# A change to a kernel

A Trainium2 kernel in raw Bass. Each change is traced through the code before it is run; then its result is given, and at the end why.

## The inputs

From the reference program:

~~~python
kernel_name = 'mk_rec_standalone_d1_rec_r8_3a40f9'
~~~

The reference program's inputs, by name, type and shape:

~~~text
r_items: int32 [1024, 50]
r_alias_inputs: int32 [1024, 50]
L0_rec_item_emb: float32 [37501, 128]
L0_rec_adj_values: float32 [450000]
L0_rec_Wq: float32 [128, 128]
L0_rec_bq: float32 [128]
L0_rec_Wk: float32 [128, 128]
L0_rec_bk: float32 [128]
L0_rec_Wv: float32 [128, 128]
L0_rec_bv: float32 [128]
L0_rec_inputs: int32 [256, 50]
L0_rec_adj_indices: int32 [2, 450000]
~~~

## The kernel

This version passes the check below. Parts that the changes do not touch are left out, as marked.

~~~python
from contextlib import ExitStack
import concourse.bass as bass
from concourse import mybir
F32 = mybir.dt.float32
BF16 = mybir.dt.bfloat16
I32 = mybir.dt.int32
ALU = mybir.AluOpType
ACT = mybir.ActivationFunctionType
AX = mybir.AxisListType
P = 128
N_NODES = 37501
DIM = 128
N_EDGES = 450000
SESSIONS = 1024
LENGTH = 50
EPS = 1e-12
W_K = 12.0
LAYERS = 2
BIN_NODES = 256
BINS = -(-N_NODES // BIN_NODES)
BLOCKS = BINS * BIN_NODES // P
TABLE_ROWS = BLOCKS * P
TABLE_WORDS = BLOCKS * DIM
GROUP = 3
QUARTER_COLS = 2 * GROUP
BODY_COLS = 4 * QUARTER_COLS
SORT_TURNS = -(-N_EDGES // (P * BODY_COLS))
COLS = SORT_TURNS * BODY_COLS
RECORD = 4
HIGHS = (BINS - 1) // 16 + 1
LOWS = 16
COUNT_COLS = 8
COUNT_CHUNK = COLS // 7
COUNT_GROUPS = COUNT_CHUNK // COUNT_COLS
QUARTER = 8
BODY_TILES = 4 * QUARTER
MOST_TILES = (COLS * P + BINS * (P - 1)) // P
TURNS = -(-MOST_TILES // BODY_TILES)
TILES = TURNS * BODY_TILES
TILE_COLS = -(-TILES // P)
EMB_BLOCKS = 3
EMB_TURNS = BLOCKS // EMB_BLOCKS
NORM_BLOCKS = 7
NORM_CHUNKS = BLOCKS // NORM_BLOCKS
SESSION_GROUPS = SESSIONS // P
PART = 10
PARTS = LENGTH // PART
SCORE_COLS = 1024
SCORE_SLOTS = 3
TURN_COLS = SCORE_SLOTS * SCORE_COLS
SCORE_TURNS = N_NODES // TURN_COLS
SCORE_TAIL = N_NODES - TURN_COLS * SCORE_TURNS
SUM_AFTER = {0: 0, 1: 1, 2: 2, 4: 3}
MEET = 6
EXP_TURN = 9
MIX_TURN = 10
assert MIX_TURN + 2 == SCORE_TURNS
assert COUNT_CHUNK * 7 == COLS and COUNT_GROUPS * COUNT_COLS == COUNT_CHUNK
assert EMB_TURNS * EMB_BLOCKS == BLOCKS and EMB_TURNS < TURNS
assert NORM_CHUNKS * NORM_BLOCKS == BLOCKS and NORM_CHUNKS % 2 == 0
assert SCORE_TAIL <= SCORE_COLS and HIGHS * COUNT_COLS <= P and TILE_COLS * P >= TILES
def each_turn(engine, count):
    def run(body):
        body(0)
        with engine.Fori(1, count) as i:
            body(i)
    return run
def held(engine, value):
    return value if isinstance(value, int) else engine.to_reg(value)
def wait_past(engine, semaphore, value):
    if not (isinstance(value, int) and value <= 0):
        engine.wait_ge(semaphore, value)
def bass_graph_session_scores(
    nc, emb, edge_src, edge_dst, edge_val, items, alias, wq_t, bq, wk, bk, wv_t, bv, scores
):
    sorted_edges = nc.dram_tensor("sorted_edges", [P * TILES, RECORD], I32, kind="Internal").ap()
    h1_table = nc.dram_tensor("h1_table", [TABLE_ROWS, DIM], F32, kind="Internal").ap()
    g_table = nc.dram_tensor("g_table", [TABLE_ROWS, DIM], F32, kind="Internal").ap()
    tile_places = nc.dram_tensor("tile_places", [P, TILE_COLS], I32, kind="Internal").ap()
    sorted_v = sorted_edges.rearrange("(p t) w -> p (t w)", p=P)
    emb_v = emb.rearrange("(j p) d -> p j d", p=P)
    h1_v = h1_table.rearrange("(j p) d -> p j d", p=P)
    g_v = g_table.rearrange("(j p) d -> p j d", p=P)
    ctx = ExitStack()
    with ctx:
        def sb(name, shape, dt):
            return ctx.enter_context(nc.sbuf_tensor(name, shape, dt))
        def sem(name):
            return ctx.enter_context(nc.semaphore(name))
        table = sb("table", [P, TABLE_WORDS], F32)
        table_b = table[:, :].rearrange("p (j d) -> p j d", d=DIM)
        work = sb("work", [P, 8192], F32)
        side = sb("side", [P, 4096], F32)
        def in_table(k, dt=F32, cols=COLS):
            return table[:, k * COLS:k * COLS + cols].bitcast(dt)
# ... lines 96 to 102 left out
        at = 8 * COLS + GROUP + 1
# ... lines 104 to 117 left out
        rows = work[:, 0:4096].rearrange("p (s d) -> p s d", d=DIM)
        places = work[:, 4096:8192].rearrange("p (s n) -> p s n", n=BIN_NODES)
        tile_place = side[0:1, 0:P * TILE_COLS].bitcast(I32)
        emb_part = side[:, P * TILE_COLS:P * TILE_COLS + EMB_BLOCKS * DIM].rearrange("p (j d) -> p j d", d=DIM)
        NW = NORM_BLOCKS * DIM
        squares = [side[:, k * NW:(k + 1) * NW].rearrange("p (j d) -> p j d", d=DIM) for k in range(2)]
        normed = [side[:, (2 + k) * NW:(3 + k) * NW].rearrange("p (j d) -> p j d", d=DIM) for k in range(2)]
        row_scale = work[:, (PARTS + 1) * PART * DIM:(PARTS + 1) * PART * DIM + BLOCKS]
        out_stage = [side[:, k * SCORE_COLS:(k + 1) * SCORE_COLS] for k in range(SCORE_SLOTS)]
        sess_sum, part_sum, turned, q_t, select = (
            side[:, TURN_COLS + k * P:TURN_COLS + (k + 1) * P] for k in range(5))
        def seq_part(parity, x):
            at = (parity if x == 0 else x + 1) * PART * DIM
            return work[:, at:at + PART * DIM].rearrange("p (l d) -> p l d", d=DIM)
# ... lines 132 to 135 left out
        before, ones_b, zeros_b = (patterns[:, 592 + 64 * k:656 + 64 * k].bitcast(BF16) for k in range(3))
# ... lines 137 to 145 left out
        ident = sb("ident", [P, P], F32)
# ... lines 147 to 164 left out
        staged = [sb(f"staged{q}", [P, QUARTER_COLS, RECORD], I32) for q in range(4)]
        edges = [sb(f"edges{q}", [P, QUARTER * RECORD], I32) for q in range(4)]
        S = SESSION_GROUPS * LENGTH
        items_f, alias_f, picked, match = (
            work[:, 4096 + k * S:4096 + (k + 1) * S] for k in range(4))
        items_i, alias_i = (work[:, 4096 + k * S:4096 + (k + 1) * S].bitcast(I32) for k in range(4, 6))
        picked_i = sb("picked_i", [P, S + 2 * LENGTH], I32)
        group_items = [sb(f"group_items{k}", [P, LENGTH], I32) for k in range(2)]
        small = TURN_COLS + 5 * P
        spare = (PARTS + 1) * PART * DIM + BLOCKS
        assert spare + P <= 8192
        select_t = [side[:, small:small + P], work[:, spare:spare + P]]
        att, prob = side[:, small + 128:small + 178], side[:, small + 178:small + 228]
        qk = side[:, small + 228:small + 229 + DIM]
        tiny = sb("tiny", [P, 8], F32)
        banks = ctx.enter_context(nc.psum_tensor("banks", [P, 8, 512], F32))
        GB = GROUP * BINS
# ... lines 182 to 185 left out
        def product_ps(q, k):
            return banks[:, 4 * (q % 2) + k // 2, 256 * (k % 2):256 * (k % 2) + 256]
        def pair(k):
            return banks[:, 2 * k:2 * k + 2, :].rearrange("p b n -> p (b n)")
# ... lines 190 to 218 left out
        products = [[sem(f"products{y}{q}") for q in range(4)] for y in range(LAYERS)]
        folded = [[sem(f"folded{y}{q}") for q in range(4)] for y in range(LAYERS)]
        folds = [sem(f"folds{y}") for y in range(LAYERS)]
        h1_written = sem("h1_written")
        items_picked = sem("items_picked")
        pick_step = sem("pick_step")
        emb_in = sem("emb_in")
        emb_added = sem("emb_added")
        g_written = sem("g_written")
        squared = [sem(f"squared{k}") for k in range(2)]
        summed = [sem(f"summed{k}") for k in range(2)]
        rooted = sem("rooted")
        norm_step = sem("norm_step")
        normalized = [sem(f"normalized{k}") for k in range(2)]
        g_turned = [sem(f"g_turned{k}") for k in range(2)]
        g_placed = [sem(f"g_placed{k}") for k in range(2)]
        numbers_split = sem("numbers_split")
        numbers_turned = sem("numbers_turned")
        edges_masked = sem("edges_masked")
# ... lines 238 to 262 left out
        def uses_before(k, g, i):
            return g * (SCORE_TURNS + (k == 0)) + i
        def all_groups(engine, scores_of):
            @each_turn(engine, (SESSION_GROUPS - 2) // 2)
            def _(i):
                for parity in range(2):
                    scores_of(i * 2 + parity, parity, True)
            scores_of(SESSION_GROUPS - 2, 0, True)
            scores_of(SESSION_GROUPS - 1, 1, False)
        block = ctx.enter_context(nc.Block())
        @block.sync
        def _(sp):
# ... lines 275 to 279 left out
            sp.dma_start(wk_sb[:, DIM:DIM + 1], bk).then_inc(weights_loaded, 16)
            sp.dma_start(wv_sb[:, :], wv_t).then_inc(weights_loaded, 16)
            sp.dma_start(bq_sb[:, :], bq).then_inc(weights_loaded, 16)
            sp.dma_start(bv_sb[:, :], bv).then_inc(weights_loaded, 16)
            sp.wait_ge(constants_made, 1)
            for k in range(5):
                width = TILES * RECORD // 5
                sp.dma_start(sorted_v[:, k * width:(k + 1) * width],
                             work[:, 0:width].bitcast(I32)).then_inc(h1_written, 16)
            sp.wait_ge(places_computed, 1)
            sp.dma_start(tile_places, tile_off[:, :]).then_inc(places_saved, 16)
            sp.wait_ge(places_saved, 16)
# ... lines 292 to 294 left out
            def load_edges(y, i):
                rows_before = held(sp, i * (16 * QUARTER))
                for q in range(4):
                    sp.wait_ge(scattered[3], 16 * QUARTER_COLS * SORT_TURNS)
                    wait_past(sp, gathered[y][q], rows_before)
                    wait_past(sp, weights_made[y][q], i)
                    sp.dma_start(edges[q][:, :], sorted_v[:, bass.ds(
                        i * (BODY_TILES * RECORD) + q * QUARTER * RECORD, QUARTER * RECORD)]
                    ).then_inc(edges_in[y][q], 16)
            @each_turn(sp, TURNS)
            def _(i):
                load_edges(0, i)
            for q in range(4):
                sp.wait_ge(products[0][q], TURNS)
            sp.dma_start(items_i.rearrange("p (g l) -> p g l", l=LENGTH),
                         items.rearrange("(g p) l -> p g l", p=P)).then_inc(items_loaded, 16)
            sp.dma_start(alias_i.rearrange("p (g l) -> p g l", l=LENGTH),
                         alias.rearrange("(g p) l -> p g l", p=P)).then_inc(items_loaded, 16)
            sp.wait_ge(folded[0][3], TURNS)
            sp.dma_start(h1_v, table_b).then_inc(h1_written, 16)
            sp.wait_ge(gathered[0][3], 16 * QUARTER * TURNS)
            @each_turn(sp, EMB_TURNS)
            def _(i):
                load_edges(1, i)
                wait_past(sp, emb_added, i)
                sp.dma_start(emb_part, emb_v[:, bass.ds(i * EMB_BLOCKS, EMB_BLOCKS), :]).then_inc(emb_in, 16)
            with sp.Fori(EMB_TURNS, TURNS) as i:
                load_edges(1, i)
            sp.wait_ge(folded[1][3], TURNS)
            sp.dma_start(g_v, table_b).then_inc(g_written, 16)
            @each_turn(sp, SESSION_GROUPS)
            def _(g):
                @each_turn(sp, SCORE_TURNS)
                def _(i):
                    for k in range(SCORE_SLOTS):
                        sp.wait_ge(taken[k], uses_before(k, g, i) + 1)
                        sp.dma_start(scores[bass.ds(g * P, P), bass.ds(i * TURN_COLS + k * SCORE_COLS, SCORE_COLS)],
                                     out_stage[k]).then_inc(stored[k], 16)
                sp.wait_ge(taken[0], uses_before(0, g, SCORE_TURNS) + 1)
                sp.dma_start(scores[bass.ds(g * P, P), TURN_COLS * SCORE_TURNS:N_NODES],
                             out_stage[0][:, 0:SCORE_TAIL]).then_inc(stored[0], 16)
# ... lines 336 to 338 left out
        def _(pool):
            pool.iota(row_i, [[1, BIN_NODES]], base=0, channel_multiplier=0).then_inc(patterns_made, 1)
            pool.iota(part_i[:, :], [[0, 1]], base=0, channel_multiplier=1).then_inc(patterns_made, 1)
            pool.iota(tile_i, [[1, TILE_COLS]], base=0, channel_multiplier=TILE_COLS).then_inc(patterns_made, 1)
            pool.iota(col8_i, [[0, LOWS], [1, COUNT_COLS]], base=0, channel_multiplier=0).then_inc(patterns_made, 1)
            pool.wait_ge(edges_loaded, 32)
            fixed = side[:, 0:COLS].bitcast(I32)
            pool.wait_ge(numbers_turned, 1)
            pool.tensor_scalar(fixed, src, 0.0, float(N_NODES), ALU.is_lt, ALU.mult).then_inc(pool_step, 1)
            pool.wait_ge(pool_step, 1)
            pool.tensor_tensor(src, src, fixed, ALU.add).then_inc(pool_step, 1)
            pool.wait_ge(pool_step, 2)
            pool.tensor_scalar(src, src, 0.0, float(N_NODES - 1), ALU.max, ALU.min).then_inc(edges_masked, 1)
            @each_turn(pool, SORT_TURNS)
            def _(i):
                turn = held(pool, i + 1)
                for q in range(4):
                    pool.wait_ge(h1_written, 16 * 5)
                    pool.wait_ge(target_ready[q], turn)
                    pool.wait_ge(staged_ready[q], turn)
                    for c in range(QUARTER_COLS):
                        pool.indirect_dma_start(
                            sorted_edges, bass.IndirectOffsetOnAxis(target[q][:, c:c + 1], 0),
                            staged[q][:, c, :], None,
                        ).then_inc(scattered[q], 16)
            def gather_rows(y, source):
                @each_turn(pool, TURNS)
                def _(i):
                    edges_so_far = held(pool, (i + 1) * 16)
                    for q in range(4):
                        pool.wait_ge(h1_written, 16 * (5 + y))
                        pool.wait_ge(edges_in[y][q], edges_so_far)
                        wait_past(pool, products[y][q], i)
                        for t in range(QUARTER):
                            pool.indirect_dma_start(
                                rows[:, q * QUARTER + t, :], None, source,
                                bass.IndirectOffsetOnAxis(edges[q][:, t * RECORD:t * RECORD + 1], 0),
                            ).then_inc(gathered[y][q], 16)
            gather_rows(0, emb)
            gather_rows(1, h1_table)
            @each_turn(pool, SESSION_GROUPS // 2)
            def _(i):
                for parity in range(2):
                    g = i * 2 + parity
                    groups = held(pool, g + 1)
                    mixed = [held(pool, g * PARTS - PARTS + (x + 1 if x else 0)) for x in range(PARTS)]
                    for x in range(PARTS):
                        pool.wait_ge(g_written, 16)
                        pool.wait_ge(indices_ready, groups)
                        wait_past(pool, seq_mixed, mixed[x])
                        for l in range(PART):
                            pool.indirect_dma_start(
                                seq_part(parity, x)[:, l, :], None, g_table,
                                bass.IndirectOffsetOnAxis(group_items[parity][:, x * PART + l:x * PART + l + 1], 0),
                            ).then_inc(body_in[x - 1] if x else head_in[parity], 16)
        @block.tensor
        def _(pe):
            pe.wait_ge(constants_made, 3)
            HC, LC = HIGHS * COUNT_COLS, LOWS * COUNT_COLS
# ... lines 398 to 405 left out
            def _(i):
                count(0, i * 2 + 1)
                count(1, i * 2 + 2)
# ... lines 409 to 414 left out
            def _(i):
                for c in range(8):
                    k = c % 2
                    pe.wait_ge(in_bin_made, i * 8 + c + 1)
                    wait_past(pe, rank_taken, i * 8 + c - 1)
                    o = in_bin[k]
                    pe.matmul(rank_ps[k], before, o, start=True, stop=False, skip_group_check=True)
                    pe.matmul(rank_ps[k][:, 1:3, :], ones_b,
                              o[:, 0:1, :].to_broadcast([P, 2, BINS]), start=False, stop=False, skip_group_check=True)
                    pe.matmul(rank_ps[k][:, 2:3, :], ones_b, o[:, 1:2, :], start=False, stop=True, skip_group_check=True)
                    for x in range(GROUP):
                        last = pe.matmul(total_ps[k], ones_b, o[:, x, :], start=(x == 0), stop=(x == GROUP - 1))
                    last.then_inc(ranked_by_pe, 1)
            def layer(y):
                @each_turn(pe, TURNS)
                def _(i):
                    for q in range(4):
                        pe.wait_ge(gathered[y][q], (i + 1) * (16 * QUARTER))
                        pe.wait_ge(weights_made[y][q], i + 1)
                        wait_past(pe, folded[y][(q + 2) % 4], i + (q >= 2))
                        for t in range(QUARTER):
                            for h in range(2):
                                last = pe.matmul(
                                    product_ps(q, t)[:, h * DIM:(h + 1) * DIM],
                                    places[:, (q % 2) * QUARTER + t, h * P:(h + 1) * P],
                                    rows[:, q * QUARTER + t, :], start=True, stop=True)
                        last.then_inc(products[y][q], 1)
            layer(0)
            layer(1)
            pe.wait_ge(folded[1][3], TURNS)
            @each_turn(pe, NORM_CHUNKS // 2)
            def _(i):
                for k in range(2):
                    pe.wait_ge(normalized[k], i + 1)
                    wait_past(pe, g_placed[k], i)
                    for j in range(NORM_BLOCKS):
                        last = pe.transpose(banks[:, 2 * k + j // 4, (j % 4) * P:(j % 4 + 1) * P],
                                            normed[k][:, j, :], ident[:, :])
                    last.then_inc(g_turned[k], 1)
            pe.wait_ge(weights_loaded, 16 * 6)
            for k in range(2):
                pe.wait_ge(g_placed[k], NORM_CHUNKS // 2)
            def turn_sum(g):
                pe.wait_ge(sess_summed, g + 1)
                pe.transpose(sess_t_ps, sess_sum, ident[:, :]).then_inc(sess_turned, 1)
            def make_q(g):
                pe.wait_ge(sess_placed, g + 1)
                pe.matmul(q_ps, wq_sb[:, :], turned, start=True, stop=True).then_inc(q_made, 1)
            def make_qk(g):
                pe.wait_ge(q_biased, g + 1)
                pe.matmul(qk_ps, q_t, wk_sb[:, :], start=True, stop=True).then_inc(qk_made, 1)
# ... lines 466 to 472 left out
            def make_emb(g):
                pe.wait_ge(mix_placed, g + 1)
                pe.matmul(emb_ps, turned, wv_sb[:, :], start=True, stop=False)
                pe.matmul(emb_ps, ones_f[0:1, :], bv_sb[:, :], start=False, stop=True).then_inc(emb_made, 1)
            def turn_select(g):
                pe.wait_ge(selected, g + 1)
                pe.transpose(select_ps, select, ident[:, :]).then_inc(select_turned, 1)
# ... lines 480 to 486 left out
            def slot(k, g, parity, i):
                score(k, g, parity, i, i * TURN_COLS + k * SCORE_COLS, SCORE_COLS)
# ... lines 489 to 491 left out
                def _(i):
                    for k in range(SCORE_SLOTS):
                        slot(k, g, parity, i)
# ... lines 495 to 526 left out
        def _(act):
# ... lines 528 to 539 left out
            def _(i):
                for q in range(4):
                    wait_past(act, scattered[q], i * (16 * QUARTER_COLS))
                    cols = bass.ds(i * BODY_COLS + q * QUARTER_COLS, QUARTER_COLS)
                    act.copy(staged[q][:, :, 0], src[:, cols])
                    act.copy(staged[q][:, :, 1].bitcast(F32), near[:, cols])
                    act.copy(staged[q][:, :, 2].bitcast(F32), val[:, cols]).then_inc(staged_ready[q], 1)
            def group_indices(g, k):
                act.copy(group_items[k][:, :], picked_i[:, bass.ds(g * LENGTH, LENGTH)]).then_inc(indices_ready, 1)
            act.wait_ge(items_picked, 2)
            group_indices(0, 0)
            group_indices(1, 1)
            act.wait_ge(folded[1][3], TURNS)
            @each_turn(act, NORM_CHUNKS // 2)
            def _(i):
                for k in range(2):
                    wait_past(act, summed[k], i)
                    blocks = bass.ds(i * (2 * NORM_BLOCKS) + k * NORM_BLOCKS, NORM_BLOCKS)
                    act.activation(squares[k], table_b[:, blocks, :], ACT.Square).then_inc(squared[k], 1)
            for k in range(2):
                act.wait_ge(summed[k], NORM_CHUNKS // 2)
            act.activation(row_scale, row_scale, ACT.Sqrt).then_inc(rooted, 1)
            act.wait_ge(g_written, 16)
            @each_turn(act, NORM_CHUNKS // 2)
            def _(i):
                for k in range(2):
                    act.wait_ge(g_turned[k], i + 1)
                    at = i * (2 * NORM_BLOCKS * P) + k * NORM_BLOCKS * P
                    act.copy(table[:, bass.ds(at, NW)], pair(k)[:, 0:NW]).then_inc(g_placed[k], 1)
            def bias_q(g):
                act.wait_ge(q_made, g + 1)
                act.activation(q_t, q_ps, ACT.Identity, bias=bq_sb[:, :]).then_inc(q_biased, 1)
            def exponentials(g, parity):
                act.wait_ge(att_made, g + 1)
                act.activation(prob, att, ACT.Exp, bias=tiny[:, 0:1], scale=float(DIM) ** -0.5,
                               accum_out=tiny[:, 1:2]).then_inc(exp_made, 1)
                group_indices(g + 2, parity)
            def emb_norms(g):
                act.wait_ge(emb_made, g + 1)
                act.activation(q_t, emb_ps, ACT.Square, accum_out=tiny[:, 3:4]).then_inc(emb_squared, 1)
                act.wait_ge(emb_squared, g + 1)
                act.activation(tiny[:, 4:5], tiny[:, 3:4], ACT.Sqrt).then_inc(emb_rooted, 1)
            def take(k, g, i, width):
                act.wait_ge(scored[k], uses_before(k, g, i) + 1)
                wait_past(act, stored[k], uses_before(k, g, i) * 16)
                act.copy(out_stage[k][:, 0:width], pair(k)[:, 0:width]).then_inc(taken[k], 1)
            def scores_of(g, parity, more):
                @each_turn(act, MEET)
                def _(i):
                    take(0, g, i, SCORE_COLS)
                    take(2, g, i, SCORE_COLS)
# ... lines 591 to 611 left out
        def _(dve):
            steps = [0]
            def done(instruction):
                steps[0] += 1
                instruction.then_inc(dve_step, 1)
                dve.wait_ge(dve_step, steps[0])
# ... lines 618 to 646 left out
            def highs_lows(k, col):
                for h in range(HIGHS):
                    dve.tensor_scalar(is_high[k][:, h, :], high[:, bass.ds(col, COUNT_CHUNK)], float(h), None,
                                      ALU.is_equal)
                for l in range(LOWS):
                    last = dve.tensor_scalar(is_low[k][:, l, :], low[:, bass.ds(col, COUNT_CHUNK)], float(l), None,
                                             ALU.is_equal)
                last.then_inc(highs_lows_made, 1)
            dve.wait_ge(numbers_turned, 2)
            highs_lows(0, 0)
            dve.wait_ge(h1_written, 16 * 5)
            @each_turn(dve, 3)
            def _(i):
                wait_past(dve, counted, i * 2)
                highs_lows(1, i * (2 * COUNT_CHUNK) + COUNT_CHUNK)
                dve.wait_ge(counted, i * 2 + 1)
                highs_lows(0, i * (2 * COUNT_CHUNK) + 2 * COUNT_CHUNK)
# ... lines 664 to 668 left out
            HC = HIGHS * COUNT_COLS
# ... lines 670 to 684 left out
            def one_hot(k, col):
                for x in range(GROUP):
                    last = dve.tensor_scalar(in_bin[k][:, x, :], row_b, bin_of[:, bass.ds(col + x, 1)], None,
                                             ALU.is_equal)
                last.then_inc(in_bin_made, 1)
# ... lines 690 to 692 left out
            def _(i):
                for c in range(8):
                    k, q = c % 2, c // 2
                    one_hot(1 - k, i * BODY_COLS + (c + 1) * GROUP)
                    dve.wait_ge(ranked_by_pe, i * 8 + c + 1)
                    wait_past(dve, base_moved, i * 8 + c)
                    dve.tensor_tensor(ranked[k], rank_ps[k], base[:, None, :].to_broadcast([P, GROUP, BINS]),
                                      ALU.add).then_inc(rank_step, 1)
                    dve.wait_ge(rank_step, (i * 8 + c) * 2 + 1)
                    dve.tensor_tensor(base, base, total_ps[k], ALU.add).then_inc(base_moved, 1)
                    dve.tensor_tensor(ranked[k], ranked[k], in_bin[k], ALU.mult).then_inc(rank_step, 1)
                    dve.wait_ge(rank_step, (i * 8 + c) * 2 + 2)
                    with nc.allow_low_precision(reason="positions are whole numbers below 2**24"):
                        dve.tensor_reduce(pos[q][:, k * GROUP:(k + 1) * GROUP], ranked[k], AX.X,
                                          ALU.add).then_inc(rank_taken, 1)
                    if k == 1:
                        dve.wait_ge(rank_taken, i * 8 + c + 1)
                        dve.tensor_scalar(slot_of[:, :], pos[q][:, :], P - 1, None, ALU.bitwise_and).then_inc(pick_step, 1)
                        dve.tensor_scalar(tile_of[:, :], pos[q][:, :], 7, None, ALU.logical_shift_right).then_inc(pick_step, 1)
                        dve.wait_ge(pick_step, (i * 4 + q) * 2 + 2)
                        wait_past(dve, scattered[q], i * (16 * QUARTER_COLS))
                        dve.scalar_tensor_tensor(out=target[q][:, :], in0=slot_of[:, :], scalar=float(TILES),
                                                 in1=tile_of[:, :], op0=ALU.mult, op1=ALU.add).then_inc(target_ready[q], 1)
# ... lines 716 to 724 left out
            def weights(q, t):
                e = edges[q][:, t * RECORD:(t + 1) * RECORD].bitcast(F32)
                return dve.tensor_scalar(places[:, (q % 2) * QUARTER + t, :], row_f, e[:, 1:2], e[:, 2:3],
                                         ALU.is_equal, ALU.mult)
            def layer(y):
                def fold(i, q, ahead):
                    dve.wait_ge(products[y][q], i + 1)
                    q2 = (q + 2) % 4
                    if ahead:
                        dve.wait_ge(edges_in[y][q2], (i + 1 + (q >= 2)) * 16)
                    _, off = nc.values_load_multi_w_load_instructions(
                        tile_place[0:1, bass.ds(i * BODY_TILES + q * QUARTER, QUARTER)], engines=[dve.engine],
                        min_val=0, max_val=TABLE_WORDS - BIN_NODES,
                        skip_runtime_bounds_check_because="the places are computed on the chip, one of BINS")
                    for t in range(QUARTER):
                        into = table[:, bass.ds(off[t], 2 * DIM)]
                        if t:
                            wait_past(dve, folds[y], (i * 4 + q) * (QUARTER - 1) + t)
                        else:
                            wait_past(dve, folded[y][(q + 3) % 4], i + (q > 0))
                        dve.tensor_tensor(into, into, product_ps(q, t), ALU.add).then_inc(
                            folds[y] if t < QUARTER - 1 else folded[y][q], 1)
                        if ahead:
                            made = weights(q2, t)
                    if ahead:
                        made.then_inc(weights_made[y][q2], 1)
                for q in range(2):
                    dve.wait_ge(edges_in[y][q], 16)
                    for t in range(QUARTER):
                        made = weights(q, t)
                    made.then_inc(weights_made[y][q], 1)
                @each_turn(dve, TURNS - 1 if y == 0 else EMB_TURNS)
                def _(i):
                    for q in range(4):
                        fold(i, q, True)
                    if y:
                        dve.wait_ge(emb_in, (i + 1) * 16)
                        dve.wait_ge(folded[y][3], i + 1)
                        part = table_b[:, bass.ds(i * EMB_BLOCKS, EMB_BLOCKS), :]
                        dve.tensor_tensor(part, part, emb_part, ALU.add).then_inc(emb_added, 1)
                        dve.wait_ge(emb_added, i + 1)
                if y:
                    with dve.Fori(EMB_TURNS, TURNS - 1) as i:
                        for q in range(4):
                            fold(i, q, True)
                for q in range(4):
                    fold(TURNS - 1, q, q < 2)
            layer(0)
            dve.wait_ge(items_loaded, 32)
            dve.wait_ge(gathered[0][3], 16 * QUARTER * TURNS)
            for x, n, y in ((items_i, N_NODES, items_f), (alias_i, LENGTH, alias_f)):
                done(dve.tensor_scalar(y, x, 0.0, float(n), ALU.is_lt, ALU.mult))
# ... lines 777 to 784 left out
            def _(j):
                dve.wait_ge(pick_step, j * 2 + picks)
                dve.scalar_tensor_tensor(
                    out=match_g, in0=alias_g, scalar=row_f[:, bass.ds(j, 1)],
                    in1=items_g[:, :, bass.ds(j, 1)].to_broadcast([P, SESSION_GROUPS, LENGTH]),
                    op0=ALU.is_equal, op1=ALU.mult).then_inc(pick_step, 1)
                dve.wait_ge(pick_step, j * 2 + picks + 1)
                dve.tensor_tensor(picked, picked, match, ALU.add).then_inc(pick_step, 1)
            dve.wait_ge(pick_step, picks + 2 * LENGTH)
            dve.memset(picked_i[:, S:S + 2 * LENGTH], 0).then_inc(items_picked, 1)
            dve.tensor_copy(picked_i[:, 0:S], picked).then_inc(items_picked, 1)
            dve.wait_ge(h1_written, 16 * 6)
            dve.wait_ge(items_picked, 2)
            layer(1)
            @each_turn(dve, NORM_CHUNKS // 2)
            def _(i):
                for k in range(2):
                    dve.wait_ge(squared[k], i + 1)
                    dve.tensor_reduce(row_scale[:, bass.ds(i * (2 * NORM_BLOCKS) + k * NORM_BLOCKS, NORM_BLOCKS)],
                                      squares[k], AX.X, ALU.add).then_inc(summed[k], 1)
            dve.wait_ge(rooted, 1)
            dve.tensor_scalar(row_scale, row_scale, EPS * (LAYERS + 1), None, ALU.max).then_inc(norm_step, 1)
            dve.wait_ge(norm_step, 1)
            dve.reciprocal(row_scale, row_scale).then_inc(norm_step, 1)
            dve.wait_ge(norm_step, 2)
            @each_turn(dve, NORM_CHUNKS // 2)
            def _(i):
                for k in range(2):
                    wait_past(dve, g_turned[k], i)
                    blocks = bass.ds(i * (2 * NORM_BLOCKS) + k * NORM_BLOCKS, NORM_BLOCKS)
                    dve.tensor_tensor(normed[k], table_b[:, blocks, :],
                                      row_scale[:, blocks][:, :, None].to_broadcast([P, NORM_BLOCKS, DIM]),
                                      ALU.mult).then_inc(normalized[k], 1)
            for k in range(2):
                dve.wait_ge(g_turned[k], NORM_CHUNKS // 2)
            ATT_STEPS = 3 * PARTS + 2 * (PARTS - 1) + 7
            def steps_of(g):
                n = [0]
                def step(instruction):
                    n[0] += 1
                    instruction.then_inc(att_step, 1)
                    dve.wait_ge(att_step, g * ATT_STEPS + n[0])
                return step, n
# ... lines 828 to 872 left out
            def take(g, i):
                dve.wait_ge(scored[1], uses_before(1, g, i) + 1)
                wait_past(dve, stored[1], uses_before(1, g, i) * 16)
                dve.tensor_copy(out_stage[1], pair(1)).then_inc(taken[1], 1)
# ... lines 877 to 890 left out
def kernel(**inputs):
# ... lines 892 to 894 left out
    def flat(x):
        return np.ascontiguousarray(x)
    emb = np.zeros((TABLE_ROWS, DIM), np.float32)
# ... lines 898 to 903 left out
    val[:N_EDGES] = inputs["L0_rec_adj_values"]
    arrays = {
        "emb": emb,
        "edge_src": flat(edges[1].reshape(P, COLS)),
        "edge_dst": flat(edges[0].reshape(P, COLS)),
        "edge_val": val.reshape(P, COLS),
        "items": flat(inputs["r_items"]),
# ... lines 911 to 920 left out
    args = [nc.dram_tensor(k, v.shape, mybir.dt.from_np(v.dtype), kind="ExternalInput").ap()
            for k, v in named.items()]
    args.append(nc.dram_tensor("out_scores", [SESSIONS, N_NODES], F32, kind="ExternalOutput").ap())
# ... lines 924 to 927 left out
~~~

## The check

Each version is built for the chip and then run in the instruction-level simulator with its race detector on. The run must end, and the outputs must be finite and agree with the reference within bounds. A version can fail by a data race, a semaphore race, a deadlock, NaN or inf, wrong values, a read of memory that it has not written, or a refusal by the build. The simulator fills memory that was never written with NaN and refuses most reads of bytes that still belong to an earlier tile. The race detector takes semaphore waits and drains, with what follows from them, as order. Queue order serves between TensorE's matmuls and transposes, except in the row-tile case below; on another engine it does not order a compute instruction's write after an earlier compute instruction's read, whatever the distance. It also counts as data races, when nothing orders them, two engines on one PSUM bank and 32-partition quadrant, reads included; two matmuls from different row tiles of one tiling mode into one bank and quadrant; and two Pool instructions in which different Q7 cores both read or both write the same 16 partitions, the cores being counted from each operand's start partition. A wait on an engine's compute instruction covers its earlier compute instructions. Most reads of SBUF or PSUM bytes last written under another tensor's name are refused, padding included.

## Change 1, to the kernel above

~~~diff
--- before.py
+++ after.py
@@ -42,6 +42,8 @@
 EMB_TURNS = BLOCKS // EMB_BLOCKS
 NORM_BLOCKS = 7
 NORM_CHUNKS = BLOCKS // NORM_BLOCKS
+ROW_STAGES = 6
+ROW_TURNS = NORM_CHUNKS // ROW_STAGES
 SESSION_GROUPS = SESSIONS // P
 PART = 10
 PARTS = LENGTH // PART
@@ -57,7 +59,7 @@
 assert MIX_TURN + 2 == SCORE_TURNS
 assert COUNT_CHUNK * 7 == COLS and COUNT_GROUPS * COUNT_COLS == COUNT_CHUNK
 assert EMB_TURNS * EMB_BLOCKS == BLOCKS and EMB_TURNS < TURNS
-assert NORM_CHUNKS * NORM_BLOCKS == BLOCKS and NORM_CHUNKS % 2 == 0
+assert NORM_CHUNKS * NORM_BLOCKS == BLOCKS and NORM_CHUNKS % 2 == 0 and ROW_TURNS * ROW_STAGES == NORM_CHUNKS
 assert SCORE_TAIL <= SCORE_COLS and HIGHS * COUNT_COLS <= P and TILE_COLS * P >= TILES
 def each_turn(engine, count):
     def run(body):
@@ -71,14 +73,13 @@
     if not (isinstance(value, int) and value <= 0):
         engine.wait_ge(semaphore, value)
 def bass_graph_session_scores(
-    nc, emb, edge_src, edge_dst, edge_val, items, alias, wq_t, bq, wk, bk, wv_t, bv, scores
+    nc, emb, emb_t, edge_src, edge_dst, edge_val, items, alias, wq_t, bq, wk, bk, wv_t, bv, scores
 ):
     sorted_edges = nc.dram_tensor("sorted_edges", [P * TILES, RECORD], I32, kind="Internal").ap()
     h1_table = nc.dram_tensor("h1_table", [TABLE_ROWS, DIM], F32, kind="Internal").ap()
     g_table = nc.dram_tensor("g_table", [TABLE_ROWS, DIM], F32, kind="Internal").ap()
     tile_places = nc.dram_tensor("tile_places", [P, TILE_COLS], I32, kind="Internal").ap()
     sorted_v = sorted_edges.rearrange("(p t) w -> p (t w)", p=P)
-    emb_v = emb.rearrange("(j p) d -> p j d", p=P)
     h1_v = h1_table.rearrange("(j p) d -> p j d", p=P)
     g_v = g_table.rearrange("(j p) d -> p j d", p=P)
     ctx = ExitStack()
@@ -88,7 +89,6 @@
         def sem(name):
             return ctx.enter_context(nc.semaphore(name))
         table = sb("table", [P, TABLE_WORDS], F32)
-        table_b = table[:, :].rearrange("p (j d) -> p j d", d=DIM)
         work = sb("work", [P, 8192], F32)
         side = sb("side", [P, 4096], F32)
         def in_table(k, dt=F32, cols=COLS):
@@ -118,11 +118,12 @@
         rows = work[:, 0:4096].rearrange("p (s d) -> p s d", d=DIM)
         places = work[:, 4096:8192].rearrange("p (s n) -> p s n", n=BIN_NODES)
         tile_place = side[0:1, 0:P * TILE_COLS].bitcast(I32)
-        emb_part = side[:, P * TILE_COLS:P * TILE_COLS + EMB_BLOCKS * DIM].rearrange("p (j d) -> p j d", d=DIM)
-        NW = NORM_BLOCKS * DIM
-        squares = [side[:, k * NW:(k + 1) * NW].rearrange("p (j d) -> p j d", d=DIM) for k in range(2)]
-        normed = [side[:, (2 + k) * NW:(3 + k) * NW].rearrange("p (j d) -> p j d", d=DIM) for k in range(2)]
-        row_scale = work[:, (PARTS + 1) * PART * DIM:(PARTS + 1) * PART * DIM + BLOCKS]
+        EW = EMB_BLOCKS * P
+        emb_part = side[:, P * TILE_COLS:P * TILE_COLS + EW]
+        NW = NORM_BLOCKS * P
+        row_stage = [work[:, k * NW:(k + 1) * NW] for k in range(ROW_STAGES)]
+        squares = [side[:, k * NW:(k + 1) * NW] for k in range(2)]
+        row_scale = side[:, 2 * NW:2 * NW + BLOCKS]
         out_stage = [side[:, k * SCORE_COLS:(k + 1) * SCORE_COLS] for k in range(SCORE_SLOTS)]
         sess_sum, part_sum, turned, q_t, select = (
             side[:, TURN_COLS + k * P:TURN_COLS + (k + 1) * P] for k in range(5))
@@ -165,13 +166,15 @@
         staged = [sb(f"staged{q}", [P, QUARTER_COLS, RECORD], I32) for q in range(4)]
         edges = [sb(f"edges{q}", [P, QUARTER * RECORD], I32) for q in range(4)]
         S = SESSION_GROUPS * LENGTH
+        PICK_AT = ROW_STAGES * NW
+        assert PICK_AT + 6 * S <= 8192
         items_f, alias_f, picked, match = (
-            work[:, 4096 + k * S:4096 + (k + 1) * S] for k in range(4))
-        items_i, alias_i = (work[:, 4096 + k * S:4096 + (k + 1) * S].bitcast(I32) for k in range(4, 6))
+            work[:, PICK_AT + k * S:PICK_AT + (k + 1) * S] for k in range(4))
+        items_i, alias_i = (work[:, PICK_AT + k * S:PICK_AT + (k + 1) * S].bitcast(I32) for k in range(4, 6))
         picked_i = sb("picked_i", [P, S + 2 * LENGTH], I32)
         group_items = [sb(f"group_items{k}", [P, LENGTH], I32) for k in range(2)]
         small = TURN_COLS + 5 * P
-        spare = (PARTS + 1) * PART * DIM + BLOCKS
+        spare = (PARTS + 1) * PART * DIM
         assert spare + P <= 8192
         select_t = [side[:, small:small + P], work[:, spare:spare + P]]
         att, prob = side[:, small + 128:small + 178], side[:, small + 178:small + 228]
@@ -219,19 +222,20 @@
         products = [[sem(f"products{y}{q}") for q in range(4)] for y in range(LAYERS)]
         folded = [[sem(f"folded{y}{q}") for q in range(4)] for y in range(LAYERS)]
         folds = [sem(f"folds{y}") for y in range(LAYERS)]
-        h1_written = sem("h1_written")
+        edges_cleared = sem("edges_cleared")
+        rows_turned = [sem(f"rows_turned{k}") for k in range(ROW_STAGES)]
+        rows_staged = [sem(f"rows_staged{k}") for k in range(ROW_STAGES)]
+        rows_saved = [sem(f"rows_saved{k}") for k in range(ROW_STAGES)]
         items_picked = sem("items_picked")
         pick_step = sem("pick_step")
         emb_in = sem("emb_in")
         emb_added = sem("emb_added")
-        g_written = sem("g_written")
         squared = [sem(f"squared{k}") for k in range(2)]
         summed = [sem(f"summed{k}") for k in range(2)]
         rooted = sem("rooted")
         norm_step = sem("norm_step")
-        normalized = [sem(f"normalized{k}") for k in range(2)]
-        g_turned = [sem(f"g_turned{k}") for k in range(2)]
-        g_placed = [sem(f"g_placed{k}") for k in range(2)]
+        scale_turned = [sem(f"scale_turned{k}") for k in range(3)]
+        normalized = [sem(f"normalized{k}") for k in range(3)]
         numbers_split = sem("numbers_split")
         numbers_turned = sem("numbers_turned")
         edges_masked = sem("edges_masked")
@@ -285,7 +289,7 @@
             for k in range(5):
                 width = TILES * RECORD // 5
                 sp.dma_start(sorted_v[:, k * width:(k + 1) * width],
-                             work[:, 0:width].bitcast(I32)).then_inc(h1_written, 16)
+                             work[:, 0:width].bitcast(I32)).then_inc(edges_cleared, 16)
             sp.wait_ge(places_computed, 1)
             sp.dma_start(tile_places, tile_off[:, :]).then_inc(places_saved, 16)
             sp.wait_ge(places_saved, 16)
@@ -310,18 +314,23 @@
                          items.rearrange("(g p) l -> p g l", p=P)).then_inc(items_loaded, 16)
             sp.dma_start(alias_i.rearrange("p (g l) -> p g l", l=LENGTH),
                          alias.rearrange("(g p) l -> p g l", p=P)).then_inc(items_loaded, 16)
-            sp.wait_ge(folded[0][3], TURNS)
-            sp.dma_start(h1_v, table_b).then_inc(h1_written, 16)
+            def save_rows(y, into):
+                @each_turn(sp, ROW_TURNS)
+                def _(i):
+                    for k in range(ROW_STAGES):
+                        sp.wait_ge(rows_staged[k], i + (y * ROW_TURNS + 1))
+                        sp.dma_start(into[:, bass.ds(i * (ROW_STAGES * NORM_BLOCKS) + k * NORM_BLOCKS, NORM_BLOCKS), :],
+                                     row_stage[k].rearrange("p (j d) -> p j d", d=DIM)).then_inc(rows_saved[k], 16)
+            save_rows(0, h1_v)
             sp.wait_ge(gathered[0][3], 16 * QUARTER * TURNS)
             @each_turn(sp, EMB_TURNS)
             def _(i):
                 load_edges(1, i)
                 wait_past(sp, emb_added, i)
-                sp.dma_start(emb_part, emb_v[:, bass.ds(i * EMB_BLOCKS, EMB_BLOCKS), :]).then_inc(emb_in, 16)
+                sp.dma_start(emb_part, emb_t[:, bass.ds(i * EW, EW)]).then_inc(emb_in, 16)
             with sp.Fori(EMB_TURNS, TURNS) as i:
                 load_edges(1, i)
-            sp.wait_ge(folded[1][3], TURNS)
-            sp.dma_start(g_v, table_b).then_inc(g_written, 16)
+            save_rows(1, g_v)
             @each_turn(sp, SESSION_GROUPS)
             def _(g):
                 @each_turn(sp, SCORE_TURNS)
@@ -353,7 +362,7 @@
             def _(i):
                 turn = held(pool, i + 1)
                 for q in range(4):
-                    pool.wait_ge(h1_written, 16 * 5)
+                    pool.wait_ge(edges_cleared, 16 * 5)
                     pool.wait_ge(target_ready[q], turn)
                     pool.wait_ge(staged_ready[q], turn)
                     for c in range(QUARTER_COLS):
@@ -366,7 +375,6 @@
                 def _(i):
                     edges_so_far = held(pool, (i + 1) * 16)
                     for q in range(4):
-                        pool.wait_ge(h1_written, 16 * (5 + y))
                         pool.wait_ge(edges_in[y][q], edges_so_far)
                         wait_past(pool, products[y][q], i)
                         for t in range(QUARTER):
@@ -375,6 +383,8 @@
                                 bass.IndirectOffsetOnAxis(edges[q][:, t * RECORD:t * RECORD + 1], 0),
                             ).then_inc(gathered[y][q], 16)
             gather_rows(0, emb)
+            for k in range(ROW_STAGES):
+                pool.wait_ge(rows_saved[k], 16 * ROW_TURNS)
             gather_rows(1, h1_table)
             @each_turn(pool, SESSION_GROUPS // 2)
             def _(i):
@@ -383,7 +393,8 @@
                     groups = held(pool, g + 1)
                     mixed = [held(pool, g * PARTS - PARTS + (x + 1 if x else 0)) for x in range(PARTS)]
                     for x in range(PARTS):
-                        pool.wait_ge(g_written, 16)
+                        for k in range(ROW_STAGES):
+                            pool.wait_ge(rows_saved[k], 2 * 16 * ROW_TURNS)
                         pool.wait_ge(indices_ready, groups)
                         wait_past(pool, seq_mixed, mixed[x])
                         for l in range(PART):
@@ -433,27 +444,44 @@
                         pe.wait_ge(weights_made[y][q], i + 1)
                         wait_past(pe, folded[y][(q + 2) % 4], i + (q >= 2))
                         for t in range(QUARTER):
-                            for h in range(2):
-                                last = pe.matmul(
-                                    product_ps(q, t)[:, h * DIM:(h + 1) * DIM],
-                                    places[:, (q % 2) * QUARTER + t, h * P:(h + 1) * P],
-                                    rows[:, q * QUARTER + t, :], start=True, stop=True)
+                            last = pe.matmul(product_ps(q, t), rows[:, q * QUARTER + t, :],
+                                             places[:, (q % 2) * QUARTER + t, :], start=True, stop=True)
                         last.then_inc(products[y][q], 1)
+            def turn_rows(y):
+                pe.wait_ge(folded[y][3], TURNS)
+                for i in range(ROW_TURNS):
+                    for k in range(ROW_STAGES):
+                        if k < 3:
+                            wait_past(pe, rows_staged[k + 3], i + y * ROW_TURNS)
+                        else:
+                            pe.wait_ge(rows_staged[k - 3], i + (y * ROW_TURNS + 1))
+                        before_it = i * ROW_STAGES + k - 3
+                        if y == 1 and before_it >= 0:
+                            pe.wait_ge(squared[before_it % 2], before_it // 2 + 1)
+                        for j in range(NORM_BLOCKS):
+                            at = i * (ROW_STAGES * NW) + k * NW + j * P
+                            last = pe.transpose(banks[:, 2 * (k % 3) + j // 4, (j % 4) * P:(j % 4 + 1) * P],
+                                                table[:, at:at + P], ident[:, :])
+                        last.then_inc(rows_turned[k], 1)
+                for k in range(ROW_STAGES):
+                    pe.wait_ge(rows_staged[k], (y + 1) * ROW_TURNS)
             layer(0)
+            turn_rows(0)
             layer(1)
-            pe.wait_ge(folded[1][3], TURNS)
-            @each_turn(pe, NORM_CHUNKS // 2)
-            def _(i):
-                for k in range(2):
-                    pe.wait_ge(normalized[k], i + 1)
-                    wait_past(pe, g_placed[k], i)
-                    for j in range(NORM_BLOCKS):
-                        last = pe.transpose(banks[:, 2 * k + j // 4, (j % 4) * P:(j % 4 + 1) * P],
-                                            normed[k][:, j, :], ident[:, :])
-                    last.then_inc(g_turned[k], 1)
+            turn_rows(1)
+            for k in range(2):
+                pe.wait_ge(squared[k], NORM_CHUNKS // 2)
+            pe.wait_ge(norm_step, 2)
+            for c in range(NORM_CHUNKS):
+                wait_past(pe, normalized[c % 3], c // 3)
+                for j in range(NORM_BLOCKS):
+                    b = c * NORM_BLOCKS + j
+                    last = pe.transpose(banks[:, 2 * (c % 3) + j // 4, (j % 4) * P:(j % 4 + 1) * P],
+                                        row_scale[:, b:b + 1].to_broadcast([P, P]), ident[:, :])
+                last.then_inc(scale_turned[c % 3], 1)
             pe.wait_ge(weights_loaded, 16 * 6)
-            for k in range(2):
-                pe.wait_ge(g_placed[k], NORM_CHUNKS // 2)
+            for k in range(3):
+                pe.wait_ge(normalized[k], NORM_CHUNKS // 3)
             def turn_sum(g):
                 pe.wait_ge(sess_summed, g + 1)
                 pe.transpose(sess_t_ps, sess_sum, ident[:, :]).then_inc(sess_turned, 1)
@@ -544,28 +572,27 @@
                     act.copy(staged[q][:, :, 0], src[:, cols])
                     act.copy(staged[q][:, :, 1].bitcast(F32), near[:, cols])
                     act.copy(staged[q][:, :, 2].bitcast(F32), val[:, cols]).then_inc(staged_ready[q], 1)
+            def stage_rows(y):
+                @each_turn(act, ROW_TURNS)
+                def _(i):
+                    for k in range(0, ROW_STAGES, 1 if y else 2):
+                        act.wait_ge(rows_turned[k], i + (y * ROW_TURNS + 1))
+                        if k % 2 == 0:
+                            wait_past(act, rows_saved[k], i * 16 + y * (16 * ROW_TURNS))
+                            act.copy(row_stage[k], pair(k % 3)[:, 0:NW]).then_inc(rows_staged[k], 1)
+                        if y:
+                            wait_past(act, summed[k % 2], i * (ROW_STAGES // 2) + k // 2)
+                            act.activation(squares[k % 2], pair(k % 3)[:, 0:NW], ACT.Square).then_inc(squared[k % 2], 1)
+            stage_rows(0)
             def group_indices(g, k):
                 act.copy(group_items[k][:, :], picked_i[:, bass.ds(g * LENGTH, LENGTH)]).then_inc(indices_ready, 1)
             act.wait_ge(items_picked, 2)
             group_indices(0, 0)
             group_indices(1, 1)
-            act.wait_ge(folded[1][3], TURNS)
-            @each_turn(act, NORM_CHUNKS // 2)
-            def _(i):
-                for k in range(2):
-                    wait_past(act, summed[k], i)
-                    blocks = bass.ds(i * (2 * NORM_BLOCKS) + k * NORM_BLOCKS, NORM_BLOCKS)
-                    act.activation(squares[k], table_b[:, blocks, :], ACT.Square).then_inc(squared[k], 1)
+            stage_rows(1)
             for k in range(2):
                 act.wait_ge(summed[k], NORM_CHUNKS // 2)
             act.activation(row_scale, row_scale, ACT.Sqrt).then_inc(rooted, 1)
-            act.wait_ge(g_written, 16)
-            @each_turn(act, NORM_CHUNKS // 2)
-            def _(i):
-                for k in range(2):
-                    act.wait_ge(g_turned[k], i + 1)
-                    at = i * (2 * NORM_BLOCKS * P) + k * NORM_BLOCKS * P
-                    act.copy(table[:, bass.ds(at, NW)], pair(k)[:, 0:NW]).then_inc(g_placed[k], 1)
             def bias_q(g):
                 act.wait_ge(q_made, g + 1)
                 act.activation(q_t, q_ps, ACT.Identity, bias=bq_sb[:, :]).then_inc(q_biased, 1)
@@ -654,7 +681,7 @@
                 last.then_inc(highs_lows_made, 1)
             dve.wait_ge(numbers_turned, 2)
             highs_lows(0, 0)
-            dve.wait_ge(h1_written, 16 * 5)
+            dve.wait_ge(edges_cleared, 16 * 5)
             @each_turn(dve, 3)
             def _(i):
                 wait_past(dve, counted, i * 2)
@@ -760,7 +787,7 @@
                     if y:
                         dve.wait_ge(emb_in, (i + 1) * 16)
                         dve.wait_ge(folded[y][3], i + 1)
-                        part = table_b[:, bass.ds(i * EMB_BLOCKS, EMB_BLOCKS), :]
+                        part = table[:, bass.ds(i * EW, EW)]
                         dve.tensor_tensor(part, part, emb_part, ALU.add).then_inc(emb_added, 1)
                         dve.wait_ge(emb_added, i + 1)
                 if y:
@@ -769,7 +796,21 @@
                             fold(i, q, True)
                 for q in range(4):
                     fold(TURNS - 1, q, q < 2)
+            def stage_rows(y):
+                @each_turn(dve, ROW_TURNS)
+                def _(i):
+                    for k in range(ROW_STAGES):
+                        if k % 2:
+                            dve.wait_ge(rows_turned[k], i + (y * ROW_TURNS + 1))
+                            wait_past(dve, rows_saved[k], i * 16 + y * (16 * ROW_TURNS))
+                            dve.tensor_copy(row_stage[k], pair(k % 3)[:, 0:NW]).then_inc(rows_staged[k], 1)
+                        if y:
+                            dve.wait_ge(squared[k % 2], i * (ROW_STAGES // 2) + (k // 2 + 1))
+                            blocks = bass.ds(i * (ROW_STAGES * NORM_BLOCKS) + k * NORM_BLOCKS, NORM_BLOCKS)
+                            dve.tensor_reduce(row_scale[:, blocks], squares[k % 2].rearrange("p (j d) -> p j d", d=DIM),
+                                              AX.X, ALU.add).then_inc(summed[k % 2], 1)
             layer(0)
+            stage_rows(0)
             dve.wait_ge(items_loaded, 32)
             dve.wait_ge(gathered[0][3], 16 * QUARTER * TURNS)
             for x, n, y in ((items_i, N_NODES, items_f), (alias_i, LENGTH, alias_f)):
@@ -793,30 +834,23 @@
             dve.wait_ge(pick_step, picks + 2 * LENGTH)
             dve.memset(picked_i[:, S:S + 2 * LENGTH], 0).then_inc(items_picked, 1)
             dve.tensor_copy(picked_i[:, 0:S], picked).then_inc(items_picked, 1)
-            dve.wait_ge(h1_written, 16 * 6)
+            for k in range(ROW_STAGES):
+                dve.wait_ge(rows_saved[k], 16 * ROW_TURNS)
             dve.wait_ge(items_picked, 2)
             layer(1)
-            @each_turn(dve, NORM_CHUNKS // 2)
-            def _(i):
-                for k in range(2):
-                    dve.wait_ge(squared[k], i + 1)
-                    dve.tensor_reduce(row_scale[:, bass.ds(i * (2 * NORM_BLOCKS) + k * NORM_BLOCKS, NORM_BLOCKS)],
-                                      squares[k], AX.X, ALU.add).then_inc(summed[k], 1)
+            stage_rows(1)
             dve.wait_ge(rooted, 1)
             dve.tensor_scalar(row_scale, row_scale, EPS * (LAYERS + 1), None, ALU.max).then_inc(norm_step, 1)
             dve.wait_ge(norm_step, 1)
             dve.reciprocal(row_scale, row_scale).then_inc(norm_step, 1)
-            dve.wait_ge(norm_step, 2)
-            @each_turn(dve, NORM_CHUNKS // 2)
-            def _(i):
-                for k in range(2):
-                    wait_past(dve, g_turned[k], i)
-                    blocks = bass.ds(i * (2 * NORM_BLOCKS) + k * NORM_BLOCKS, NORM_BLOCKS)
-                    dve.tensor_tensor(normed[k], table_b[:, blocks, :],
-                                      row_scale[:, blocks][:, :, None].to_broadcast([P, NORM_BLOCKS, DIM]),
-                                      ALU.mult).then_inc(normalized[k], 1)
-            for k in range(2):
-                dve.wait_ge(g_turned[k], NORM_CHUNKS // 2)
+            @each_turn(dve, NORM_CHUNKS // 3)
+            def _(i):
+                for k in range(3):
+                    dve.wait_ge(scale_turned[k], i + 1)
+                    part = table[:, bass.ds(i * (3 * NW) + k * NW, NW)]
+                    dve.tensor_tensor(part, part, pair(k)[:, 0:NW], ALU.mult).then_inc(normalized[k], 1)
+            for k in range(3):
+                dve.wait_ge(normalized[k], NORM_CHUNKS // 3)
             ATT_STEPS = 3 * PARTS + 2 * (PARTS - 1) + 7
             def steps_of(g):
                 n = [0]
@@ -904,6 +938,7 @@
     val[:N_EDGES] = inputs["L0_rec_adj_values"]
     arrays = {
         "emb": emb,
+        "emb_t": flat(emb.T),
         "edge_src": flat(edges[1].reshape(P, COLS)),
         "edge_dst": flat(edges[0].reshape(P, COLS)),
         "edge_val": val.reshape(P, COLS),
~~~

### Trace

1. Hunks in order.
- Constants: `ROW_STAGES = 6`, `ROW_TURNS`.
- New DRAM input `emb_t`; `emb_v` and `table_b` go.
- `emb_part` and `squares` become flat. `row_stage` is six slices of `work`. `row_scale` moves to `side`. The pick buffers move to `PICK_AT`, and `spare` moves.
- Semaphores: `h1_written`, `g_written`, `g_turned` and `g_placed` go; `edges_cleared`, `rows_turned/staged/saved[6]` and `scale_turned[3]` come; `normalized` grows to 3.
- SP: `save_rows` replaces the two whole-table stores; `emb_t` is loaded.
- Pool: waits move to `rows_saved`.
- PE: the layer matmul swaps operands; `turn_rows` and the scale transposes are added.
- ACT: `stage_rows` is added; the squares now read PSUM.
- DVE: `stage_rows` is added; the table is scaled in place.
- Host: `emb.T` is added.

2. Sizes. BINS = 147, BLOCKS = 294, TABLE_WORDS = 37632, NORM_CHUNKS = 42, ROW_TURNS = 7, NW = 896, TURNS = 115, TILE_COLS = 29. `PICK_AT` = 5376, and 5376 + 2400 = 7776 <= 8192. `spare` = 7680, ending at 7808. `emb_part` is side[3712:4096]. `row_scale` is side[1792:2086]. Both new asserts hold, and no SBUF tensor is added.

3. Is the new matmul right? `pe.matmul(product_ps(q, t), rows[...], places[...])` gives rows.T @ places = [128 dims, 256 nodes], 256 fp32 columns in half a bank. DVE adds it to `table[:, off:off+256]`, so the table is dim-major with column = node. `emb_t[:, i*384 ...]` matches that layout. The transposes of `table[:, at:at+P]` give node-major rows, as `h1_v` and `g_v` expect. The layout is consistent.

4. Does `row_stage` (work[0:5376]) collide with `rows` or `places`? The writers wait for `rows_turned[k]`, which PE raises after `pe.wait_ge(folded[y][3], TURNS)` and after all its matmuls, so earlier reads and gathers are covered. The items DMAs land at 6976 to 7776, outside the stages and after `products[0][q]` reaches 115. For layer 1, Pool and DVE both wait for `rows_saved[k]` >= 112 on all six before refilling `rows` and `places`. The sequence gathers wait for 224. These lines close it.

5. Stage reuse and DMA counts. In turn i of layer y the writer waits for `rows_saved[k]` >= 16i + 112y, and SP waits for `rows_staged[k]` >= i + 7y + 1. Trip 0: no wait, then 1. Trip 3: 48, then 4. Last trip with y = 1: 96 + 112 = 208, then 14. Only one DMA per semaphore is in flight, so no threshold is met by mixed increments.

6. PSUM reuse in `turn_rows(0)`. Chunk m uses pair m % 3. k = 0, i = 0 skips its wait, but `folded[0][3]` >= 115 has ended the DVE reads of all banks. k = 3, i = 0 waits for `rows_staged[0]` >= 1; k = 0, i = 1 waits for `rows_staged[3]` >= 1; k = 5, i = 6 waits for `rows_staged[2]` >= 7. With y = 0, even k is read only by ACT and odd k only by DVE, so each pair has one reader at a time. Layer 0 holds.

7. PSUM reuse in `turn_rows(1)`. PE also waits for `squared[m'%2]` >= m'//2 + 1 with m' = m - 3. For m = 3: squared[0] >= 1. For m = 41: m' = 38, squared[0] >= 20. Against PE the pairs are protected from both readers.

8. Are the two readers ordered with each other when y = 1? Take k = 1, i = 0. PE raises `rows_turned[1]` to 8 with chunk 1 in pair(1), banks 2 and 3.
- ACT: `act.wait_ge(rows_turned[k], i + (y * ROW_TURNS + 1))` is met at 8. k is odd, so no copy. `wait_past(act, summed[k % 2], 0)` is skipped. Then `act.activation(squares[k % 2], pair(k % 3)[:, 0:NW], ACT.Square)` reads banks 2 and 3 on all partitions.
- DVE: after k = 0 (wait `squared[0]` >= 1, reduce), it waits for `rows_turned[1]` >= 8 and `rows_saved[1]` >= 112, then `dve.tensor_copy(row_stage[k], pair(k % 3)[:, 0:NW])` reads the same banks 2 and 3.

9. Does any wait close step 8? DVE before its copy holds only `squared[0]` >= 1, the ACT square of chunk 0. Its `squared[1]` wait comes after the copy. ACT before its square of chunk 1 holds nothing from DVE; `rows_staged[1]` is never waited on by ACT. `summed[0]` is waited on at k = 2, later. Neither precedes the other. In a middle trip, m = 21 (i = 3, k = 3): ACT waits for `summed[1]` >= 10, the sum of chunk 19, while the DVE copy of chunk 21 follows its sum of chunk 20. Still unordered. The same holds for m = 41, and for all 21 odd chunks. The Trainium skill's PSUM page states that two different engines on one bank and quadrant raise `PSUM_COLLISION`, ScalarE read with VectorE read included. The check counts reads too.

10. Could timing part them? The ACT square of chunk 1 may begin when its square of chunk 0 ends, while DVE does the 896-element reduce of chunk 0 and then its copy. These spans are near each other, and no semaphore separates them, so the missing order stands on any schedule.

11. Remaining places. ACT squares into side[0:1792] over `tile_place`: the place loads precede the last folds on DVE, covered by `folded[1][3]`. `row_scale` gets 21 sums per parity, and ACT waits for 21 on each. The scale transposes read after `norm_step` >= 2. Chunk c waits for `normalized[c%3]` >= c//3, at most 13, so bank reuse is ordered. `row_scale[:, b:b+1].to_broadcast([P, P])` transposed gives each column its node's scale. `take` overwrites `side` only after later PE work. The in-place table scaling follows all row transposes through `squared`, `summed`, `rooted` and `scale_turned`. No deadlock cycle shows: PE waits three chunks back, ACT two back. Semaphores grow by 17; the whole total is not printed.

12. Parts of `attend`, `score`, `count` and `kernel` are left out, and nothing above rests on them.

13. Weighing: everything up to the end of layer 1 appears ordered, and values would be right. The first fault is in `stage_rows(1)`: ACT's Square and DVE's copy read banks 2 and 3 of chunk 1 with no order. The forecast is a data race by PSUM bank conflict.

Verdict before the run: it fails with a data race (chance of passing: 5 in 100).

### Result

The version failed with a data race.

~~~text
PsumBankConflict: PSUM bank conflict (core 0): DVE READ(banks) and the earlier Activation READ(banks) both use PSUM bank 2, partitions 0-31, and nothing orders them: the earlier instruction is Activation instruction #1794 and engine DVE is only synchronized with Activation instructions through #1793.
Prior Instruction I-5020 : ACT Activation wait:S[rows_turned1]>=8 out=[dt.float32@side_set+896:[[4096, 128], [1, 896]]] in=[dt.float32@banks_set+1024:[[4096, 128], [1, 896]], 0, 1, 0] func=ActivationFunctionType.Square  update:S[squared1]++1
Current Instruction I-9155 : DVE TensorCopy wait:S[rows_saved1]>=112 out=[dt.float32@work_set+896:[[8192, 128], [1, 896]]] in=[dt.float32@banks_set+1024:[[4096, 128], [1, 896]]]  update:S[rows_staged1]++1
~~~

## Trying a fix

Steps 8 and 9 found it: Activation #1794, waiting for `rows_turned1` >= 8, is the Square of chunk 1, and the DVE TensorCopy to `work_set+896` is its staging copy. Both read from `banks_set+1024`, bank 2. The existing `squared` wait must precede the copy.

~~~diff
--- before.py
+++ after.py
@@ -801,4 +801,6 @@
                 def _(i):
                     for k in range(ROW_STAGES):
+                        if y:
+                            dve.wait_ge(squared[k % 2], i * (ROW_STAGES // 2) + (k // 2 + 1))
                         if k % 2:
                             dve.wait_ge(rows_turned[k], i + (y * ROW_TURNS + 1))
@@ -806,5 +808,4 @@
                             dve.tensor_copy(row_stage[k], pair(k % 3)[:, 0:NW]).then_inc(rows_staged[k], 1)
                         if y:
-                            dve.wait_ge(squared[k % 2], i * (ROW_STAGES // 2) + (k // 2 + 1))
                             blocks = bass.ds(i * (ROW_STAGES * NORM_BLOCKS) + k * NORM_BLOCKS, NORM_BLOCKS)
                             dve.tensor_reduce(row_scale[:, blocks], squares[k % 2].rearrange("p (j d) -> p j d", d=DIM),
~~~

For every odd chunk m, DVE now waits for `squared[1]` >= m // 2 + 1 before copying, so the Square is over. That Square needs only the sum of chunk m - 2, which DVE has already issued, so no cycle arises. PE still waits for both readers before reuse. Thresholds, counts and space stay unchanged. The remaining risk is a fault in the scale transposes or left-out attention lines that this early stop hid. Chance of passing: 88 in 100.

The patched version passed the check.

The run confirms the patch: Square and copy are ordered for all 21 odd chunks, and no hidden fault showed; the patched version was not run on a chip. It gives up the overlap of Square with the copy of the same odd chunk. "must precede" is too strong: ACT could wait for `rows_staged[k]` before an odd chunk's Square instead. "needs only the sum of chunk m - 2" is false: Square also needs `rows_turned[k]`, and ACT's earlier waits; for chunk 1 the sum's wait is skipped.

## Why change 1 failed

The deciding rule is that two engines on one PSUM bank and 32-partition quadrant conflict even when both only read, unless something orders them. It comes from the check, and the Trainium skill's PSUM page measured ScalarE-read with VectorE-read as a collision that mostly returns wrong data to the readers, so on a chip the results can be wrong when the reads overlap (not run). Before change 1, the squares came from `table_b` in SBUF, so ScalarE and VectorE did not read one PSUM pair there.

The trace in hindsight. The forecast of a data race was right, and steps 8 and 9 decided it.

Step 9 overstates twice. "ACT before its square of chunk 1 holds nothing from DVE" is false: `act.wait_ge(items_picked, 2)` comes first, and `rows_turned[1]` itself follows the folds. "DVE before its copy holds only `squared[0]` >= 1" omits `rows_turned[1]` >= 8 and `rows_saved[1]` >= 112, which step 8 lists. None of these orders the pair.

Step 12's "nothing above rests on them" is false: step 11's closure for `take` rests on the left-out lines of `score`, where `scored` is raised. In step 1, "Pool: waits move to `rows_saved`" is not the whole change: the scatter's wait moves to `edges_cleared`, and layer 0's gathers lose theirs.

Step 10's "These spans are near each other" is a guess; the missing order does not need it. The counts in steps 2, 5, 7 and 11 recount correctly, 17 semaphores included. The patched version leaves the places of steps 4, 5, 7 and 11 as they were and passes, which supports their closures.

To carry over. When a change moves an engine's input from SBUF to PSUM, list every access to that bank in the same 32-partition quadrants, and find what orders each pair on different engines; waits that protect the banks against TensorE do not order ScalarE's read against VectorE's read of the same chunk.
